# A change to a kernel

A Trainium2 kernel in raw Bass. Each change is traced through the code before it is run; then its result is given, and at the end why.

## The inputs

From the reference program:

~~~python
kernel_name = 'mk_sandwich_d1_jaxref_r8_7b3f67'
_drawn_inputs = setup_inputs
def setup_inputs(seed: int=0):
    np.random.seed(seed)
    _w = jnp.asarray
    def _L0_attn_setup():
        import jax, jax.numpy as jnp
        import numpy as np
        B, S, D, H, HD = (2, 256, 128, 16, 64)
        key = jax.random.key(seed)
        ks = jax.random.split(key, 5)
        sc = 1.0 / np.sqrt(D)
        return {'x': jax.random.normal(ks[0], (B, S, D), jnp.float32), 'Wq': jax.random.normal(ks[1], (D, H, HD), jnp.float32) * sc, 'bq': jnp.zeros((H, HD), jnp.float32), 'Wk': jax.random.normal(ks[2], (D, H, HD), jnp.float32) * sc, 'bk': jnp.zeros((H, HD), jnp.float32), 'Wv': jax.random.normal(ks[3], (D, H, HD), jnp.float32) * sc, 'bv': jnp.zeros((H, HD), jnp.float32), 'Wo': jax.random.normal(ks[4], (H, HD, D), jnp.float32) * (1.0 / np.sqrt(H * HD)), 'bo': jnp.zeros((D,), jnp.float32)}
    _L0_attn_in = _L0_attn_setup()
    def _L0_ffn_setup():
        import jax, jax.numpy as jnp
        import numpy as np
        D_MODEL, D_FF, RANK = (128, 512, 32)
        B, S = (4, 512)
        key = jax.random.key(seed)
        ks = jax.random.split(key, 7)
        return {'x': jax.random.normal(ks[0], (B, S, D_MODEL), dtype=jnp.float32), 'U1': jax.random.normal(ks[1], (D_MODEL, RANK), dtype=jnp.float32) * 0.02, 'V1': jax.random.normal(ks[2], (RANK, D_FF), dtype=jnp.float32) * 0.02, 'b1': jnp.zeros((D_FF,), dtype=jnp.float32), 'U2': jax.random.normal(ks[3], (D_FF, RANK), dtype=jnp.float32) * 0.02, 'V2': jax.random.normal(ks[4], (RANK, D_MODEL), dtype=jnp.float32) * 0.02, 'b2': jnp.zeros((D_MODEL,), dtype=jnp.float32)}
    _L0_ffn_in = _L0_ffn_setup()
    _d = {'L0_attn_x': _L0_attn_in['x'], 'L0_attn_Wq': _L0_attn_in['Wq'], 'L0_attn_bq': _L0_attn_in['bq'], 'L0_attn_Wk': _L0_attn_in['Wk'], 'L0_attn_bk': _L0_attn_in['bk'], 'L0_attn_Wv': _L0_attn_in['Wv'], 'L0_attn_bv': _L0_attn_in['bv'], 'L0_attn_Wo': _L0_attn_in['Wo'], 'L0_attn_bo': _L0_attn_in['bo'], 'L0_ffn_U1': _L0_ffn_in['U1'], 'L0_ffn_V1': _L0_ffn_in['V1'], 'L0_ffn_b1': _L0_ffn_in['b1'], 'L0_ffn_U2': _L0_ffn_in['U2'], 'L0_ffn_V2': _L0_ffn_in['V2'], 'L0_ffn_b2': _L0_ffn_in['b2']}
    _x0 = _d['L0_attn_x']
    _d['L0_attn_x'] = jax.random.normal(jax.random.fold_in(jax.random.key(seed), 1), (2, 2048, 128), dtype=_x0.dtype)
    del _x0
    return _d
def setup_inputs(seed=0):
    import zlib
    import numpy as np
    out = dict(_drawn_inputs(seed))
    spreads = {'L0_attn_bq': (0.0, 0.269),
     'L0_attn_bk': (0.0, 0.8),
     'L0_attn_bv': (0.0, 0.1),
     'L0_attn_bo': (0.0, 0.1),
     'L0_ffn_b1': (0.0, 0.408),
     'L0_ffn_b2': (0.0, 0.1)}
    factors = {'L0_ffn_U1': 8.0, 'L0_ffn_V1': 8.0, 'L0_ffn_U2': 3.36, 'L0_ffn_V2': 2.795}
    for name, (base, spread) in spreads.items():
        noise = np.random.default_rng([zlib.crc32(name.encode()), seed]).standard_normal(out[name].shape)
        drawn = base * np.exp(spread * noise) if base else spread * noise
        out[name] = jnp.asarray(drawn.astype(out[name].dtype))
    for name, factor in factors.items():
        out[name] = (out[name] * factor).astype(out[name].dtype)
    return out
~~~

## The kernel

This version passes the check below. Parts that the changes do not touch are left out, as marked.

~~~python
import concourse.bass as bass
from concourse import mybir
from contextlib import ExitStack
F32 = mybir.dt.float32
F32R = mybir.dt.float32r
ALU = mybir.AluOpType
ACT = mybir.ActivationFunctionType
AX = mybir.AxisListType
P = 128
B, S, D = 2, 2048, 128
H, HD = 16, 64
FF, RANK = 512, 32
EPS = 1e-5
PAIRS = H // 2
T = S // P
CH = 512
NC = S // CH
TC = CH // P
SCALE = float(HD) ** -0.5
UNITS = PAIRS * B
CHUNKS = UNITS * NC
STEPS = CHUNKS * T
DOUBLES = STEPS // 2
PER_CHUNK = T // 2
RING = 8
Q_RING = 4
SHARE, GROUP = 192, 4
LAST_SHARE = 384
LEAD = 22
# ... lines 30 to 47 stand in the diff
R1 = [469, 477, 485, 493, 501, 503, 508]
T1 = [470, 478, 486, 494, 502, 503, 508]
X1 = [471, 479, 487, 495, 503, 504, 509]
ST2 = [472, 480, 488, 496, 503, 505, 510]
R2 = [473, 481, 489, 497, 505, 506, 511]
# ... lines 53 to 59 left out
SPLIT = 3 * RANK
def keys_at(u, c, d):
    at = K_AT if u else FIRST_K_AT
    return (u + 1, at[c, d]) if (c, d) in at and u + 1 < UNITS else None
def keys_in(n):
    return keys_at(n // (PER_CHUNK * NC), n // PER_CHUNK % NC, n % PER_CHUNK) if n >= 0 else None
def values_at(u, c, d):
    if u == 0 and (c, d) in OWN_V_AT:
        return 0, *OWN_V_AT[c, d]
    at = V_AT if u else FIRST_V_AT
    return (u + 1, *at[c, d]) if (c, d) in at and u + 1 < UNITS else None
# ... lines 71 to 74 left out
def ffn_at(n, stage):
    return [g for g, at in enumerate(stage) if at == n]
def spare_banks():
    out = {}
    def use(*key):
        out[key] = f"r{len(out) % 3}"
    for n in range(DOUBLES):
        G, u, c, d = n // PER_CHUNK, n // (PER_CHUNK * NC), n // PER_CHUNK % NC, n % PER_CHUNK
        for st in (2 * n + LEAD, 2 * n + LEAD + 1):
            for h in range(2 if st < STEPS else 0):
                use("max", 2 * st + h)
        if keys_at(u, c, d):
            v, k = keys_at(u, c, d)
            use("K", v * NC + k)
        if values_at(u, c, d):
            v, t0, nt = values_at(u, c, d)
            use("V", v * T + t0)
        if d == Q_AT and G + 2 < CHUNKS:
# ... lines 93 to 98 stand in the diff
        if n == CENTRE_AT:
            use("U")
        for g in ffn_at(n, XT):
            use("xT", g)
        for g in ffn_at(n, P_AT):
            use("p", g)
        if d == L_AT and 0 < G <= CHUNKS - COLUMN_CHUNKS:
            use("L", G - 1)
        if n in COLUMNS_AT:
            use("L", COLUMNS_AT[n])
# ... lines 109 to 111 left out
    for k, key in enumerate(order):
        out[key] = ("r0", "r1", "r2", "o")[k % 4]
    return out
SPARE = spare_banks()
def build(nc, x, Wq, bq, Wk, bk, Wv, bv, Wo, bo, U1, V1, b1, U2, V2, b2, out):
    x_v = x.rearrange("b (t p) d -> p (b t) d", p=P)
    out_v = out.rearrange("b (t p) d -> p (b t) d", p=P)
    wq_v = Wq.rearrange("d (i h) k -> i d (h k)", h=2)
    wk_v = Wk.rearrange("d (i h) k -> i d (h k)", h=2)
    wv_v = Wv.rearrange("d (i h) k -> i d (h k)", h=2)
# ... lines 122 to 128 stand in the diff
            return ctx.enter_context(nc.sbuf_tensor(name, shape, dt))
        ident = sb("ident", [P, P])
        ones = sb("ones", [P, HD])
        m_all = sb("m_all", [P, 2, CH])
        xnT = sb("xnT", [P, B * S])
# ... lines 134 to 140 stand in the diff
        key_diff = sb("key_diff", [P, CH])
        kd_hi = sb("kd_hi", [P, 2, S], F32R)
        kd_lo = sb("kd_lo", [P, 2, S], F32R)
        q_hi = sb("q_hi", [P, Q_RING, CH], F32R)
        q_lo = sb("q_lo", [P, Q_RING, CH], F32R)
        v_sb = sb("v_sb", [P, 2, T, P])
        probs = sb("probs", [P, RING, 2, CH])
        total = sb("total", [P, 2, 2, CH])
        denom = sb("denom", [P, 2, CH])
# ... lines 150 to 163 left out
        bo_sb = sb("bo_sb", [P, D])
# ... lines 165 to 173 left out
        v2 = sb("v2", [P, D])
        b2r = sb("b2r", [P, D])
        xn = sb("xn", [P, 2, TC, D])
# ... lines 177 to 185 left out
        bank = {"s00": score_ps[0][:, 0, :], "s01": score_ps[0][:, 1, :], "s10": score_ps[1][:, 0, :],
                "s11": score_ps[1][:, 1, :], "r0": spare_ps[:, 0, :], "r1": spare_ps[:, 1, :], "r2": spare_ps[:, 2, :],
                "o": o_ps[:]}
        names = """half_ready ident_ready const_ready x_in0 x_in1 x_in2 x_in3 x_in4 x_in5 x_in6 x_in7 bo_in
            eps_added minus_mean stats_done mv_done rstd_done xn_done
# ... lines 191 to 202 stand in the diff
        f = {n: ctx.enter_context(nc.semaphore(n)) for n in f_names}
        g_in = [f["g_in0"], f["g_in1"]]
        out_dma = [f[f"out_dma{j}"] for j in range(4)]
        FFN_W_N = 16 * (3 + 3 + 1 + 1 + FF // P + 1)
# ... lines 207 to 209 left out
        hT = [v_sb[:, 0].rearrange("p t n -> p (t n)").rearrange("p (f n) -> p f n", f=FF // P),
# ... lines 211 to 223 left out
        def earlier_keys(c):
            if c == 0:
                return [(BACK, CH, key_flat[:, 0:BACK])]
            if c % 2:
                return [(0, CH, key_flat[:, BACK:BACK + CH])]
# ... lines 229 to 234 stand in the diff
        FIRST_V_BANK = "s10"
        FIRST_LATE_X = {13: 4, 15: 5, 17: 6, 18: 7}
        FIRST_MAX_BANKS = [("r0", "r1"), ("s00", "s01")] * (T // 2 + 1) + [("s10", "s11"), ("r0", "r1"), ("o", "r2"), ("r0", "r1")]
        def max_bank(n, h):
            return FIRST_MAX_BANKS[n][h] if n < LEAD else SPARE["max", 2 * n + h]
# ... lines 240 to 242 left out
        class Pe:
# ... lines 244 to 246 left out
            def take(self, name, kind, n):
                pe = self.pe
                was, k = self.user.get(name, (None, 0))
                if was == "xnT":
                    pe.wait_ge(s["xnT_done"], k + 1)
                elif was == "K" and k < NC:
                    pe.wait_ge(s["key_done"], k + 1)
                elif was == "Q" and k < 2:
                    pe.wait_ge(s["first_copied"], k + 1)
                elif was == "K":
                    pe.wait_ge(s["diff_done"], k + 1)
                elif was == "Q":
                    pe.wait_ge(s["q_split"], k - 1)
                elif was == "V":
                    pe.wait_ge(s["v_done"], k)
                elif was == "L":
                    pe.wait_ge(s["denom_copied"], k + 1)
                elif was == "Wo":
                    pe.wait_ge(s["y_done"], k + 1)
                elif was == "max":
                    pe.wait_ge(s["max_done"], k + 1)
                elif was == "o":
# ... lines 269 to 274 stand in the diff
                    pe.wait_ge(f["f_h"], k + 1)
                elif was is not None:
                    pe.wait_ge(f[{"xT": "f_xT", "p": "f_low", "q": "f_q", "z": "f_z"}[was]], k + 1)
                self.user[name] = (kind, n)
                return bank[name]
            def project_k(self, u, c, name=None):
                pe, b, slot = self.pe, u % B, u // B % 2
                ps = self.take(name or SPARE["K", u * NC + c], "K", u * NC + c)
                if c == 0:
                    pe.wait_ge(w_in[slot], W_DMA_N * (u // B // 2 + 1))
                if u < B:
                    pe.wait_ge(s["xnT_done"], u * NC + c + 1)
                cols = slice(b * S + c * CH, b * S + (c + 1) * CH)
                for h in range(2):
                    last = nc.tensor.matmul(ps[half(h), :], w_qkv[:, slot, 1, half(h)], xnT[:, cols], start=True, stop=True)
                last.then_inc(s["k_ps"], 1)
            def project_q(self, G, name=None):
                u, c = G // NC, G % NC
                b, slot = u % B, u // B % 2
                ps = self.take(name or SPARE["Q", G], "Q", G)
                cols = slice(b * S + c * CH, b * S + (c + 1) * CH)
                for h in range(2):
                    last = nc.tensor.matmul(ps[half(h), :], w_qkv[:, slot, 0, half(h)], xnT[:, cols], start=True, stop=True)
                last.then_inc(s["q_ps"], 1)
            def project_v(self, u, t0, nt, name=None):
                b, slot, at = u % B, u // B % 2, u * T + t0
                ps = self.take(name or SPARE["V", at], "V", at + nt)
                for t in range(nt):
                    for k in range(2):
                        at0 = b * S + (t0 + t) * P + k * HD
                        last = nc.tensor.matmul(ps[half(k), t * P:(t + 1) * P], xnT[:, at0:at0 + HD],
                                                w_qkv[:, slot, 2, :], start=True, stop=True)
                last.then_inc(s["v_ps"], nt)
            def max_pair(self, n):
                pe = self.pe
                G, qt, kc = max_step(n)
                u, b = G // NC, G // NC % B
                ps = [self.take(max_bank(n, h), "max", 2 * n + h) for h in range(2)]
# ... lines 313 to 316 left out
                for h in range(2):
                    last = nc.tensor.matmul(ps[h], q_hi[half(h), G % Q_RING, qt * P:(qt + 1) * P],
                                            k_hi[half(h), b, kc * CH:(kc + 1) * CH], start=True, stop=True)
                last.then_inc(s["max_ready"], 1)
            def scores(self, st):
                pe = self.pe
                G, kt, u, b, j = st // T, st % T, st // (T * NC), st // (T * NC) % B, st % 2
                if kt == 0 and G >= 2:
                    pe.wait_ge(s["q_split"], G - 1)
                elif kt == 0:
# ... lines 327 to 334 left out
                for h in range(2):
                    nc.tensor.matmul(score_ps[j][:, h, :], kd_hi[half(h), b, keys], q_hi[half(h), G % Q_RING, :],
                                     start=False, stop=False, skip_group_check=True)
                for h in range(2):
                    nc.tensor.matmul(score_ps[j][:, h, :], kd_hi[half(h), b, keys], q_lo[half(h), G % Q_RING, :],
                                     start=False, stop=False, skip_group_check=True)
                for h in range(2):
                    last = nc.tensor.matmul(score_ps[j][:, h, :], kd_lo[half(h), b, keys], q_hi[half(h), G % Q_RING, :],
                                            start=False, stop=True, skip_group_check=True)
                last.then_inc(s["score_ready"], 1)
            def values(self, st):
                pe = self.pe
                G, kt, u, b = st // T, st % T, st // (T * NC), st // (T * NC) % B
                if kt == 0:
                    self.take("o", "o", G)
                if u == 0 and kt % TC == 0:
                    pe.wait_ge(s["v_done"], kt + TC)
                elif st % (T * NC) == 0:
                    pe.wait_ge(s["v_done"], (u + 1) * T)
                pe.wait_ge(s["exp_done"], st + 1)
                for h in range(2):
                    last = nc.tensor.matmul(o_ps[half(h), :], v_sb[:, b, kt, half(h)], probs[:, st % RING, h, :],
                                            start=(kt == 0), stop=(kt == T - 1))
                last.then_inc(s["pv_done"], 1)
            def denominators(self, G):
                self.pe.wait_ge(s["sum_done"], (G + 1) * ADDS)
                self.pe.wait_ge(s["merge_done"], G + 1)
                ps = self.take(SPARE["L", G], "L", G)
                for h in range(2):
                    for k in range(2):
                        at = (2 * h + k) * 32
                        last = nc.tensor.matmul(ps[at:at + 32, 0:CH // 2], ones[:, 0:32],
                                                total[:, G % 2, h, k * (CH // 2):(k + 1) * (CH // 2)], start=True, stop=True)
                last.then_inc(s["denom_ps_ready"], 1)
            def column_denominators(self, G):
# ... lines 370 to 373 left out
                ps = self.take(SPARE["L", G], "L", G)
                for h in range(2):
                    for t in range(TC):
                        last = nc.tensor.matmul(ps[:, h * TC + t:h * TC + t + 1], total[:, G % 2, h, t * P:(t + 1) * P], ones[:, 0:1],
                                                start=True, stop=True)
                last.then_inc(s["denom_ps_ready"], 1)
            def head_projections(self, G):
                self.pe.wait_ge(s["o_copied"], G + 1)
                ps = [self.take(SPARE[f"Wo{h}", G], "Wo", G) for h in range(2)]
                for t in range(TC):
                    for h in range(2):
                        last = nc.tensor.matmul(ps[h][:, t * D:(t + 1) * D], o_sb[half(h), G % 2, t * P:(t + 1) * P],
                                                w_o[half(h), G // (B * NC) % 2, :], start=True, stop=True)
                last.then_inc(s["wo_ps_ready"], 1)
            def out_projection(self, G):
                self.pe.wait_ge(s["o_norm_done"], G + 1)
                ps = self.take(SPARE["Wo", G], "Wo", G)
                for t in range(TC):
                    for k in range(2):
                        at0 = t * P + k * HD
                        last = nc.tensor.matmul(ps[half(k), t * D:(t + 1) * D], o_sb[:, G % 2, at0:at0 + HD],
                                                w_o[:, G // (B * NC) % 2, :], start=True, stop=True)
                last.then_inc(s["wo_ps_ready"], 1)
            def transpose_x(self, g):
                ps = self.take(FIRST_XT_BANK[g], "xnT", g)
                self.pe.wait_ge(s["xn_done"], TC * (g + 1))
# ... lines 400 to 405 stand in the diff
                for k in range(2):
                    last = nc.tensor.matmul(ps[half(k), 0:SPLIT], ones[:], u1[:], start=True, stop=True)
                last.then_inc(f["f_u1_ps"], 1)
                self.user[SPARE["U",]] = "U", 0
            def xn_columns(self, g):
                self.pe.wait_ge(f["f_xn"], g + 1)
                ps = self.take(SPARE["xT", g], "xT", g)
                for t in range(TC):
                    last = nc.tensor.transpose(ps[:, t * P:(t + 1) * P], xn[:, g % 2, t, :], ident[:])
                last.then_inc(f["f_xT_ps"], 1)
            def low_rank(self, g):
# ... lines 417 to 419 left out
                ps = self.take(SPARE["p", g], "p", g)
                nc.tensor.matmul(ps[0:SPLIT, :], u1[:], xnT2[:, g % 2, :], start=True, stop=True).then_inc(f["f_p_ps"], 1)
            def hidden(self, g):
# ... lines 423 to 425 left out
                for k in range(FF // P):
                    ps = self.take(H_BANKS[k], "h", g * (FF // P) + k)
                    nc.tensor.matmul(ps, v1_split[:, k * P:(k + 1) * P], pT[g], start=True, stop=True).then_inc(f["f_h_ps"], 1)
            def second_rank(self, g):
                ps = self.take(SPARE["q", g], "q", g)
                for k in range(FF // P):
                    self.pe.wait_ge(f["f_h"], g * (FF // P) + k + 1)
                    last = nc.tensor.matmul(ps[k * RANK:(k + 1) * RANK, :], u2[:, k, :], hT[g % 2][:, k, :], start=True, stop=True)
                last.then_inc(f["f_q_ps"], 1)
            def outputs(self, g):
# ... lines 436 to 438 left out
                ps = self.take(SPARE["z", g], "z", g)
                for t in range(TC):
                    last = nc.tensor.matmul(ps[:, t * D:(t + 1) * D], q_parts[:, g % 2, t * P:(t + 1) * P], v2[:], start=True, stop=True)
                last.then_inc(f["f_z_ps"], 1)
        def pe_program(pe):
# ... lines 444 to 461 left out
            for n in range(7, LEAD):
# ... lines 463 to 465 left out
                if n == 10:
                    me.project_v(0, 0, TC, FIRST_V_BANK)
                if n in FIRST_LATE_X:
                    me.transpose_x(FIRST_LATE_X[n])
            for n in range(DOUBLES):
# ... lines 471 to 479 left out
                if values_at(u, c, d):
                    me.project_v(*values_at(u, c, d))
                if d == Q_AT and G + 2 < CHUNKS:
                    me.project_q(G + 2)
                if projected_at(G, d) is not None:
# ... lines 485 to 490 stand in the diff
                    me.xn_columns(g)
                for g in ffn_at(n, P_AT):
                    me.low_rank(g)
                if n:
# ... lines 495 to 534 left out
        def act_k(act, u, c, name=None):
            n = u * NC + c
            ps = bank[name or SPARE["K", n]]
# ... lines 538 to 540 left out
            nc.scalar.activation(k_hi[:, u % B, c * CH:(c + 1) * CH], ps, ACT.Identity,
                                 bias=b_qk[:, u // B % 2, 1:2]).then_inc(s["k_hi_done"], 1)
            if n >= 1:
                act.wait_ge(s["diff_done"], n)
            if c == 0:
                if u:
                    act.wait_ge(s["k_split"], n)
                nc.scalar.activation(key_diff[:, 0:BACK], ps[:, 0:BACK], ACT.Identity, bias=b_qk[:, u // B % 2, 1:2])
            nc.scalar.activation(key_f32[:, c % 2, :], ps, ACT.Identity, bias=b_qk[:, u // B % 2, 1:2]).then_inc(s["key_done"], 1)
        def act_k_high(act, u, c):
            n = u * NC + c
            act.wait_ge(s["diff_done"], n + 1)
# ... lines 553 to 558 stand in the diff
            if G >= Q_RING:
                act.wait_ge(s["score_ready"], (G - Q_RING + 1) * T)
            nc.scalar.activation(q_hi[:, G % Q_RING, :], ps, ACT.Identity,
                                 bias=b_qk[:, G // (B * NC) % 2, 0:1]).then_inc(s["q_hi_done"], 1)
        def act_seed(act, st):
# ... lines 564 to 566 left out
            elif st == 1:
# ... lines 568 to 571 left out
            nc.scalar.activation(score_ps[st % 2][:], m_all[:], ACT.Copy).then_inc(s["seed_done"], 1)
        def act_exp(act, st):
            act.wait_ge(s["score_ready"], st + 1)
            if st >= RING:
                was = st - RING
                G, kt = was // T, was % T
                act.wait_ge(s["pv_done"], was + 1)
                act.wait_ge(s["sum_done"], G * ADDS + max(kt, 1))
                act.wait_ge(s["part_done"], was // GROUP + 1)
            nc.scalar.activation(probs[:, st % RING], score_ps[st % 2][:], ACT.Exp, scale=SCALE).then_inc(s["exp_done"], 1)
        def act_o(act, G):
            act.wait_ge(s["pv_done"], (G + 1) * T)
            if G >= 2:
                act.wait_ge(s["wo_ps_ready"], G - 1)
            nc.scalar.activation(o_sb[:, G % 2], o_ps[:], ACT.Copy).then_inc(s["o_copied"], 1)
        def act_denom(act, G):
# ... lines 588 to 590 left out
            nc.scalar.activation(denom_4[:], bank[SPARE["L", G]][:, 0:CH // 2], ACT.Copy).then_inc(s["denom_copied"], 1)
        def act_t1(act, g):
            act.wait_ge(f["f_rs1"], g + 1)
            for t in range(TC):
                nc.scalar.activation(y_acc[:, g * TC + t, :], y_acc[:, g * TC + t, :], ACT.Identity,
                                     bias=ln_shift[:, g % 2, t:t + 1], scale=ln_rstd[:, g % 2, t:t + 1]).then_inc(f["f_t1"], 1)
        def act_xn_columns(act, g):
            if g == 0:
                act.wait_ge(f["ffn_w_in"], FFN_W_N)
                nc.scalar.activation(v1_split[:], v1_f32[:], ACT.Copy).then_inc(f["v1_high"], 1)
# ... lines 601 to 603 left out
            nc.scalar.activation(xnT2[:, g % 2, :], bank[SPARE["xT", g]], ACT.Copy).then_inc(f["f_xT"], 1)
        def act_low_rank(act, g):
            act.wait_ge(f["f_p_ps"], g + 1)
            act.wait_ge(s["score_ready"], (UNITS - 1) * NC * T)
            nc.scalar.activation(pT[g], bank[SPARE["p", g]][0:SPLIT, :], ACT.Copy).then_inc(f["f_p"], 1)
        def act_hidden(act, g):
            if g < 2:
                act.wait_ge(s["pv_done"], (UNITS - 1) * NC * T)
            else:
                act.wait_ge(f["f_q_ps"], g - 1)
            for k in range(FF // P):
                act.wait_ge(f["f_h_ps"], g * (FF // P) + k + 1)
                nc.scalar.activation(hT[g % 2][:, k, :], bank[H_BANKS[k]], ACT.Gelu_apprx_tanh, bias=b1c[:, k:k + 1]).then_inc(f["f_h"], 1)
        def act_second_rank(act, g):
# ... lines 618 to 620 left out
            nc.scalar.activation(q_parts[:, g % 2, :], bank[SPARE["q", g]], ACT.Copy).then_inc(f["f_q"], 1)
        def act_x(act, g):
            act.wait_ge(s["rstd_done"], g + 1)
            for t in range(TC):
                nc.scalar.activation(normalised_x(g)[:, t, :], y_acc[:, g * TC + t, :], ACT.Identity,
                                     bias=ln_shift[:, g, t:t + 1], scale=ln_rstd[:, g, t:t + 1]).then_inc(s["xn_done"], 1)
        def act_xnT(act, g):
            act.wait_ge(s["xnT_ps_ready"], g + 1)
            ps = bank[FIRST_XT_BANK[g]]
            nc.scalar.activation(xnT[:, g * CH:(g + 1) * CH], ps, ACT.Copy).then_inc(s["xnT_done"], 1)
        def act_copy_q(act, c, name):
            nc.scalar.activation(q_parts[:, c, :], bank[name], ACT.Identity, bias=b_qk[:, 0, 0:1]).then_inc(s["first_copied"], 1)
        def act_program(act):
# ... lines 634 to 642 left out
                if c + 1 < NC:
                    act_x(act, c + 1)
                act_k_high(act, 0, c - 1)
                act_k(act, 0, c, FIRST_K_BANK[c])
            act_q(act, 1, FIRST_Q_BANK[1])
# ... lines 648 to 653 stand in the diff
            act_xnT(act, 5)
            act_x(act, 7)
            act_xnT(act, 6)
            act_xnT(act, 7)
            act_seed(act, 0)
            act_seed(act, 1)
            for n in range(DOUBLES):
                G, u, c, d = n // PER_CHUNK, n // (PER_CHUNK * NC), n // PER_CHUNK % NC, n % PER_CHUNK
                last = n + 1 < DOUBLES and d == PER_CHUNK - 1
                act_exp(act, 2 * n)
                if last:
                    act_seed(act, 2 * n + 2)
# ... lines 666 to 671 stand in the diff
                    act_k_high(act, *keys_in(n - 1))
                if d == Q_AT and G + 2 < CHUNKS:
                    act_q(act, G + 2)
                for g in ffn_at(n, T1):
# ... lines 676 to 715 left out
        def normalise(dve, tiles, outs, slot, mv_sem, rstd_sem, out_sem, n):
            dve.wait_ge(mv_sem, n + 1)
            dve.wait_ge(rstd_sem, n + 1)
            for t in range(TC):
                nc.vector.tensor_scalar(outs[t], tiles[t], ln_mv[:, slot, t, 0:1], ln_rstd[:, slot, t:t + 1],
                                        ALU.subtract, ALU.mult).then_inc(out_sem, 1)
# ... lines 722 to 735 stand in the diff
            if n % T == 0 and h == 0 and G >= 2:
                dve.wait_ge(s["neg_max_done"], G - 1)
            nc.vector.reduce_max(max_part[:, G % 2, h, qt, kc:kc + 1], bank[max_bank(n, h)], AX.X).then_inc(s["max_done"], 1)
        def dve_neg_max(dve, G):
# ... lines 740 to 742 left out
            nc.vector.tensor_reduce(neg_max[:, G % 2, 0:2 * TC], max_part[:, G % 2].rearrange("p h q k -> p (h q) k"), AX.X, ALU.max,
                                    negate=True).then_inc(s["neg_max_done"], 1)
            dve.wait_ge(s["neg_max_done"], G + 1)
            if G >= 2:
                dve.wait_ge(s["m_out"], 64 * (G - 1))
            nc.vector.transpose(neg_rows[:, G % 2, :], neg_max[:, G % 2, :]).then_inc(s["neg_rows_done"], 1)
        def dve_k(dve, u, c, name=None):
            n = u * NC + c
            ps = bank[name or SPARE["K", n]]
            dve.wait_ge(s["key_done"], n + 1)
            dve.wait_ge(s["k_split"], n)
            for at, to, earlier in earlier_keys(c):
                ins = nc.vector.scalar_tensor_tensor(key_diff[:, at:to], ps[:, at:to], b_qk[:, u // B % 2, 1:2], earlier,
                                                     ALU.add, ALU.subtract)
            ins.then_inc(s["diff_done"], 1)
        def dve_q(dve, G, name=None):
            ps = bank[name or SPARE["Q", G]]
            dve.wait_ge(s["q_hi_done"], G + 1)
            nc.vector.scalar_tensor_tensor(q_lo[:, G % Q_RING, :], ps, b_qk[:, G // (B * NC) % 2, 0:1],
                                           q_hi[:, G % Q_RING, :].bitcast(F32), ALU.add, ALU.subtract).then_inc(s["q_split"], 1)
        def dve_part(dve, k):
# ... lines 764 to 767 left out
            at = k * GROUP % RING
            nc.vector.tensor_reduce(part_sum[:, k % (T // GROUP), 0:share(G)],
                                    probs[:, at:at + GROUP, 0, 0:share(G)].rearrange("p r n -> p n r"),
                                    AX.X, ALU.add).then_inc(s["part_done"], 1)
        def dve_merge(dve, G):
# ... lines 773 to 776 left out
            nc.vector.tensor_reduce(total[:, G % 2, 0, 0:share(G)], part_sum[:, 0:parts, 0:share(G)].rearrange("p g n -> p n g"),
                                    AX.X, ALU.add).then_inc(s["merge_done"], 1)
        def dve_last_tiles(dve):
            G = CHUNKS - 1
            so_far = total[:, G % 2, 0, 0:LAST_SHARE]
            for k in range(GROUP):
# ... lines 783 to 788 left out
                nc.vector.tensor_tensor(so_far, so_far, probs[:, st % RING, 0, 0:LAST_SHARE], ALU.add).then_inc(s["tile_added"], 1)
# ... lines 790 to 792 left out
        def norm(eng, G):
            eng.wait_ge(s["denom_dma"], 32 * (G + 1))
            eng.wait_ge(s["o_copied"], G + 1)
            eng.tensor_tensor(o_sb[:, G % 2], o_sb[:, G % 2], denom[:, G % 2], ALU.mult).then_inc(s["o_norm_done"], 1)
        def dve_y(dve, G):
            dve.wait_ge(s["wo_ps_ready"], G + 1)
            g = G // NC % B * NC + G % NC
# ... lines 800 to 806 stand in the diff
        def x1_tile(g):
            return y_acc[:, g * TC:(g + 1) * TC, :]
        def rows_of(tile):
            return [tile[:, t, :] for t in range(TC)]
        def dve_st1(dve, g):
            dve.wait_ge(s["y_done"], (PAIRS * B - B + g // NC) * NC + g % NC + 1)
# ... lines 813 to 815 left out
        def dve_centre(dve):
            dve.wait_ge(f["ffn_w_in"], FFN_W_N)
            dve.wait_ge(f["f_u1_ps"], 1)
            nc.vector.scalar_tensor_tensor(u1[:], bank[SPARE["U",]][:, 0:SPLIT], -1.0 / D, u1[:], ALU.mult, ALU.add).then_inc(f["f_u1"], 1)
# ... lines 820 to 831 left out
        def dve_x1(dve, g):
            dve.wait_ge(f["f_yn_late"], TC * (g - LATE_T1 + 1))
            dve.wait_ge(g_in[g % 2], 16 * (g // 2 + 1))
            nc.vector.tensor_tensor(x1_tile(g), x1_tile(g), xg[:, g % 2], ALU.add).then_inc(f["f_x1_late"], 1)
# ... lines 836 to 841 left out
        def over_rows(column):
            return column.unsqueeze(2).to_broadcast([P, TC, D])
        def dve_xn(dve, g):
# ... lines 845 to 847 left out
            nc.vector.tensor_tensor(xn[:, g % 2], x1_tile(g), over_rows(ln_rstd[:, 2 + g % 2, :]), ALU.mult).then_inc(f["f_xn"], 1)
        def dve_low(dve, g):
# ... lines 850 to 853 left out
            nc.vector.tensor_tensor(pT_low[g], bank[SPARE["p", g]][RANK:2 * RANK, :], pT_low[g].bitcast(F32),
                                    ALU.subtract).then_inc(f["f_low"], 1)
        def dve_z(dve, g):
# ... lines 857 to 859 left out
            nc.vector.tensor_tensor(z_tile(g), bank[SPARE["z", g]].rearrange("p (t d) -> p t d", t=TC),
                                    b2r[:].unsqueeze(1).to_broadcast([P, TC, D]), ALU.add).then_inc(f["f_z"], 1)
            dve.wait_ge(f["f_z"], g + 1)
            statistics(dve, rows_of(z_tile(g)), 4 + g, f["f_st3"], f["f_mv3"], g)
        def dve_out(dve, g):
            z = z_tile(g)
            dve.wait_ge(f["f_rs3"], g + 1)
            for t in range(TC):
                nc.vector.scalar_tensor_tensor(z[:, t, :], z[:, t, :], ln_rstd[:, 4 + g, t:t + 1], x1_tile(g)[:, t, :],
                                               ALU.mult, ALU.add).then_inc(f["f_out_late"], 1)
        def dve_columns(dve, G):
            dve.wait_ge(s["denom_ps_ready"], G + 1)
            nc.vector.reciprocal(recip_col[:, G % 2, :], bank[SPARE["L", G]][:, 0:2 * TC]).then_inc(s["denom_copied"], 1)
        def dve_head_y(dve, G):
# ... lines 874 to 876 left out
            for h in range(2):
                if h:
                    dve.wait_ge(s["y_half"], first + TC)
                for t in range(TC):
                    part = x1_tile(G // NC % B * NC + G % NC)[:, t, :]
                    ins = nc.vector.scalar_tensor_tensor(part, bank[SPARE[f"Wo{h}", G]][:, t * D:(t + 1) * D],
                                                         recip_col[:, G % 2, h * TC + t:h * TC + t + 1], part, ALU.mult, ALU.add)
# ... lines 884 to 886 left out
        def dve_program(dve):
            for g in range(NG):
                dve_x_statistics(dve, g)
            for n in range(LEAD):
                for h in range(2):
# ... lines 892 to 899 stand in the diff
                if more:
                    dve_max(dve, 2 * n + LEAD, 0)
                    dve_max(dve, 2 * n + LEAD, 1)
                for g in ffn_at(n, LOW):
# ... lines 904 to 908 left out
                if d == RECIP_AT and 0 < G <= CHUNKS - COLUMN_CHUNKS:
                    dve_recip(dve, G - 1)
                if more:
                    dve_max(dve, 2 * n + LEAD + 1, 0)
# ... lines 913 to 920 stand in the diff
                if d in part_at and (G or part_at[d] >= 0):
                    dve_part(dve, G * (T // GROUP) + part_at[d])
                if d == (0 if G == CHUNKS - 1 else MERGE_AT) and G:
                    dve_merge(dve, G - 1)
# ... lines 925 to 967 left out
        def pool_add(pool, st):
# ... lines 969 to 979 left out
            nc.gpsimd.tensor_tensor(others(total[:, G % 2], G), so_far, others(probs[:, st % RING], G), ALU.add).then_inc(s["sum_done"], 1)
        def first_diff(pool, c):
# ... lines 982 to 984 left out
            for at, to, earlier in earlier_keys(c):
                ins = nc.gpsimd.tensor_tensor(key_diff[:, at:to], key_f32[:, c % 2, at:to], earlier, ALU.subtract)
# ... lines 987 to 990 left out
        def pool_k_low(pool, u, c):
            pool.wait_ge(s["kd_hi_done"], u * NC + c + 1)
            cols = slice(c * CH, (c + 1) * CH)
            nc.gpsimd.tensor_tensor(kd_lo[:, u % B, cols], key_diff[:], kd_hi[:, u % B, cols].bitcast(F32), ALU.subtract).then_inc(s["k_split"], 1)
        def inverse_deviation(pool, slot, mv_ready, added, rstd_ready, n):
            pool.wait_ge(mv_ready, n + 1)
            nc.gpsimd.tensor_scalar(ln_var[:, slot, :], ln_mv[:, slot, :, 1], EPS, None, ALU.add).then_inc(added, 1)
            pool.wait_ge(added, n + 1)
            nc.gpsimd.tensor_tensor(ln_rstd[:, slot, :], ln_var[:, slot, :], minus_half[:], ALU.pow).then_inc(rstd_ready, 1)
        def pool_r1(pool, g):
# ... lines 1001 to 1003 left out
            elif g >= 2:
# ... lines 1005 to 1009 left out
            nc.gpsimd.tensor_scalar(ln_var[:, slot, :], ln_mv[:, slot, :, 1], EPS, None, ALU.add).then_inc(f["f_ep1"], 1)
            nc.gpsimd.tensor_scalar(ln_shift[:, slot, :], ln_mv[:, slot, :, 0], -1.0, None, ALU.mult).then_inc(f["f_nm1"], 1)
# ... lines 1012 to 1014 left out
            nc.gpsimd.tensor_tensor(ln_shift[:, slot, :], ln_shift[:, slot, :], ln_rstd[:, slot, :], ALU.mult).then_inc(f["f_rs1"], 1)
        def pool_x1(pool, g):
# ... lines 1017 to 1021 left out
            nc.gpsimd.tensor_tensor(x1_tile(g), x1_tile(g), xg[:, g % 2], ALU.add).then_inc(f["f_x1"], 1)
# ... lines 1023 to 1026 left out
        def pool_r3(pool, g):
            inverse_deviation(pool, 4 + g, f["f_mv3"], f["f_ep3"], f["f_rs3"], g)
        def pool_scale(pool, g):
            pool.wait_ge(f["f_rs3"], g + 1)
            nc.gpsimd.tensor_tensor(z_tile(g), z_tile(g), over_rows(ln_rstd[:, 4 + g, :]), ALU.mult).then_inc(f["f_zn"], 1)
# ... lines 1032 to 1037 stand in the diff
            nc.gpsimd.memset(ident[:], 0.0).then_inc(s["ident_ready"], 1)
            pool.wait_ge(s["ident_ready"], 1)
            nc.gpsimd.affine_select(out=ident[:], in_=ident[:], compare_op=ALU.not_equal, fill=1.0, base=0,
                                    pattern=[[-1, P]], channel_multiplier=1).then_inc(s["const_ready"], 1)
            nc.gpsimd.memset(ones[:], 1.0).then_inc(s["const_ready"], 1)
            nc.gpsimd.memset(neg_max[:], 0.0).then_inc(s["const_ready"], 1)
            def first_rstd(g):
                slot = g
                pool.wait_ge(s["mv_done"], g + 1)
                nc.gpsimd.tensor_scalar(ln_var[:, slot, :], ln_mv[:, slot, :, 1], EPS, None, ALU.add).then_inc(s["eps_added"], 1)
                nc.gpsimd.tensor_scalar(ln_shift[:, slot, :], ln_mv[:, slot, :, 0], -1.0, None, ALU.mult).then_inc(s["minus_mean"], 1)
# ... lines 1049 to 1051 left out
                nc.gpsimd.tensor_tensor(ln_shift[:, slot, :], ln_shift[:, slot, :], ln_rstd[:, slot, :], ALU.mult).then_inc(s["rstd_done"], 1)
# ... lines 1053 to 1059 left out
                first_diff(pool, c)
                if c == 2:
                    first_rstd(5)
            first_low_q(pool, 1)
# ... lines 1064 to 1069 stand in the diff
                    norm(pool, G - 1)
                for g in ffn_at(n, X1):
                    pool_x1(pool, g)
                for g in ffn_at(n, R1):
                    pool_r1(pool, g)
# ... lines 1075 to 1097 left out
        def weights(queue, i):
            if i >= 2:
                done = (i - 1) * B * NC
                queue.wait_ge(s["k_split"], done)
                queue.wait_ge(s["q_split"], done - 2)
                queue.wait_ge(s["v_done"], done * TC)
                queue.wait_ge(s["wo_ps_ready"], done)
# ... lines 1105 to 1111 stand in the diff
            sp.wait_ge(s["neg_rows_done"], G + 1)
            if G >= 2:
                sp.wait_ge(m_dma[G % 2], 16 * (G // 2))
            for b in range(P // 32):
                sp.dma_start(m_dram[G % 2, :, b * 32:(b + 1) * 32], neg_rows[b * 32:b * 32 + 2 * TC, G % 2, :]).then_inc(s["m_out"], 16)
        def sp_m_back(sp, G):
# ... lines 1118 to 1120 left out
            sp.dma_start(m_all[:].rearrange("p h n -> p (h n)"),
                         m_dram[G % 2].rearrange("r n -> (r n)").partition_broadcast(P)).then_inc(m_dma[G % 2], 16)
        def sp_denom_out(sp, G):
            sp.wait_ge(s["denom_copied"], G + 1)
            sp.dma_start(denom_col[:], denom_4[0:P:32, :]).then_inc(s["col_dma"], 16)
        def sp_denom_back(sp, G):
            sp.wait_ge(s["recip_done"], G + 1)
            sp.dma_start(denom_dram.rearrange("h (p n) -> (h p) n", p=HD), denom_col[:]).then_inc(s["scratch_dma"], 16)
# ... lines 1129 to 1134 stand in the diff
            thirds = [slice(k * RANK, (k + 1) * RANK) for k in range(3)]
            for k in thirds:
                sp.dma_start(u1[:, k], U1).then_inc(f["ffn_w_in"], 16)
                sp.dma_start(v1_f32[k, :], V1).then_inc(f["ffn_w_in"], 16)
            sp.dma_start(b1c[:], b1.rearrange("(f p) -> p f", p=P), allow_slow_non_contiguous=True).then_inc(f["ffn_w_in"], 16)
# ... lines 1140 to 1142 left out
            sp.dma_start(b2r[:], b2.partition_broadcast(P)).then_inc(f["ffn_w_in"], 16)
# ... lines 1144 to 1151 left out
                sp.wait_ge(f["f_out"], g + 1)
            else:
                sp.wait_ge(f["f_out_late"], TC * (g - FIN + 1))
            sp.dma_start(out_v[:, g * TC:(g + 1) * TC, :], z_tile(g)).then_inc(out_dma[g % 4], 16)
        def sp_program(sp):
# ... lines 1157 to 1162 stand in the diff
                G, u, c, d = n // PER_CHUNK, n // (PER_CHUNK * NC), n // PER_CHUNK % NC, n % PER_CHUNK
                if u % B == 0 and c == 2 and d == WEIGHTS_AT and u // B + 1 < PAIRS:
                    weights(sp, u // B + 1)
                if n == DOUBLES - 2 * NC * PER_CHUNK:
                    sp_ffn_weights(sp)
# ... lines 1168 to 1215 left out
~~~

## The check

Each version is built for the chip and then run in the instruction-level simulator with its race detector on. The run must end, and the outputs must be finite and agree with the reference within bounds. A version can fail by a data race, a semaphore race, a deadlock, NaN or inf, wrong values, a read of memory that it has not written, or a refusal by the build. The simulator fills memory that was never written with NaN and refuses most reads of bytes that still belong to an earlier tile.

## Change 1, to the kernel above

~~~diff
--- before.py
+++ after.py
@@ -30,18 +30,19 @@
 BACK = 2 * P
 ADDS = T - 1
 K_AT = {(0, 4): 0, (1, 0): 1, (1, 4): 2, (2, 0): 3}
-V_AT = {(0, 7): (0, 2), (1, 7): (2, 2), (2, 4): (4, 2), (2, 7): (6, 2), (3, 0): (8, 3), (3, 4): (11, 3), (3, 7): (14, 2)}
+V_AT = {(0, 6): (0, 4), (1, 6): (4, 4), (2, 6): (8, 4), (3, 6): (12, 4)}
 MERGE_AT, L_AT, DENOM_OUT_AT, RECIP_AT, NEG_MAX_AT, NORM_AT = 2, 3, 4, 5, 4, 7
 Q_AT, M_OUT_AT, M_BACK_AT = 2, 4, 5
 PART_AT = {3: 0, 5: 1, 6: 2, 1: -1}
 WO_AT = 1
+BIAS_AT = 3
 COLUMN_CHUNKS = 3
 COLUMNS_AT = {8 * (CHUNKS - 2) + 3: CHUNKS - 3, 8 * (CHUNKS - 1) + 1: CHUNKS - 2}
 HEADS_AT = {8 * (CHUNKS - 2) + 5: CHUNKS - 3, 8 * (CHUNKS - 1) + 2: CHUNKS - 2}
 LAST_PART_AT = {0: -1, 2: 0, 4: 1, 6: 2}
 WEIGHTS_AT = 2
 FIRST_K_AT = {(1, 0): 0, (1, 4): 1, (2, 0): 2, (2, 4): 3}
-FIRST_V_AT = {(2, 7): (0, 4), (3, 0): (4, 4), (3, 4): (8, 4), (3, 7): (12, 4)}
+FIRST_V_AT = {(1, 6): (0, 4), (2, 6): (4, 4), (3, 4): (8, 4), (3, 6): (12, 4)}
 OWN_V_AT = {(0, 0): (4, 4), (0, 1): (8, 4), (0, 2): (12, 4)}
 NG = B * NC
 ST1 = [468, 476, 484, 492, 500, 502, 507]
@@ -93,6 +94,8 @@
             use("Q", G + 2)
         if projected_at(G, d) is not None:
             use("Wo", projected_at(G, d))
+        if n == BIAS_AT:
+            use("bias")
         if n in HEADS_AT:
             use("Wo0", HEADS_AT[n])
             use("Wo1", HEADS_AT[n])
@@ -122,7 +125,8 @@
     wo_v = Wo.rearrange("(i h) k m -> i (h k) m", h=2)
     bq_v = bq.rearrange("(i h) k -> i (h k)", h=2)
     bk_v = bk.rearrange("(i h) k -> i (h k)", h=2)
-    bv_v = bv.rearrange("(i h) k -> i (h k)", h=2)
+    bv_v = bv.rearrange("(i h) k -> (h k) i", h=2)
+    wo_rows = Wo.rearrange("(i h) k m -> (h k) i m", h=2)
     ctx = ExitStack()
     with ctx:
         def sb(name, shape, dt=F32):
@@ -134,7 +138,7 @@
         y_acc = sb("y_acc", [P, B * T, D])
         w_qkv = sb("w_qkv", [P, 2, 3, P])
         b_qk = sb("b_qk", [P, 2, 2])
-        b_v = sb("b_v", [P, 2, P])
+        b_v = sb("b_v", [P, PAIRS])
         w_o = sb("w_o", [P, 2, D])
         k_hi = sb("k_hi", [P, 2, S], F32R)
         key_f32 = sb("key_f32", [P, 2, CH])
@@ -191,12 +195,12 @@
             xnT_ps_ready xnT_done first_copied first_split w_in0 w_in1 k_ps q_ps v_ps k_hi_done key_done diff_done kd_hi_done q_hi_done k_split q_split v_done
             m_out m_dma0 m_dma1 seed_done score_ready exp_done pv_done sum_done part_done merge_done tile_added denom_ps_ready
             denom_copied col_dma recip_done scratch_dma recip_col_done y_half denom_dma o_copied o_norm_done wo_ps_ready y_done max_ready max_done
-            neg_max_done neg_rows_done""".split()
+            neg_max_done neg_rows_done bias_in bias_scaled bias_ps bias_done""".split()
         s = {n: ctx.enter_context(nc.semaphore(n)) for n in names}
         x_in = [s[f"x_in{g}"] for g in range(NG)]
         w_in = [s["w_in0"], s["w_in1"]]
         m_dma = [s["m_dma0"], s["m_dma1"]]
-        W_DMA_N = 7 * 16
+        W_DMA_N = 6 * 16
         f_names = """v1_high v1_split f_low f_u1_ps f_u1 f_wst f_wmv f_wc f_ep1 f_nm1 f_ep2 f_ep3 ffn_w_in g_in0 g_in1 f_st1 f_mv1 f_rs1 f_t1 f_yn_late f_x1 f_x1_late f_st2 f_mv2
             f_rs2 f_xn f_xT_ps f_xT f_p_ps f_p f_h_ps f_h f_q_ps f_q f_z_ps f_z f_st3 f_mv3 f_rs3 f_zn f_out f_out_late
             out_dma0 out_dma1 out_dma2 out_dma3""".split()
@@ -229,6 +233,7 @@
             return [(0, BACK, key_flat[:, 2 * CH - BACK:2 * CH]), (BACK, CH, key_flat[:, 0:BACK])]
         def half(h):
             return slice(h * HD, (h + 1) * HD)
+        bias_rows = denom[:].rearrange("p h (i m) -> p (h i) m", m=D)
         FIRST_XT_BANK = ["o", "s10"] * 2 + ["o"] * 4
         FIRST_K_BANK = ["s11", "r2"] * 2
         FIRST_Q_BANK = ["r2", "s11"]
@@ -269,6 +274,8 @@
                     pe.wait_ge(s["o_copied"], k + 1)
                 elif was == "exp":
                     pe.wait_ge(s["exp_done"], k + 1)
+                elif was == "bias":
+                    pe.wait_ge(s["bias_done"], 1)
                 elif was == "U":
                     pe.wait_ge(f["f_u1"], 1)
                 elif was == "h":
@@ -400,6 +407,12 @@
                 for t in range(TC):
                     last = nc.tensor.transpose(ps[:, t * P:(t + 1) * P], normalised_x(g)[:, t, :], ident[:])
                 last.then_inc(s["xnT_ps_ready"], 1)
+            def bias(self):
+                self.pe.wait_ge(s["bias_scaled"], 4)
+                ps = self.take(SPARE["bias",], "bias", 0)
+                for k in range(2):
+                    last = nc.tensor.matmul(ps[half(k), 0:D], ones[:], bias_rows[:, 0, :], start=True, stop=True)
+                last.then_inc(s["bias_ps"], 1)
             def centre(self):
                 self.pe.wait_ge(f["ffn_w_in"], FFN_W_N)
                 ps = self.take(SPARE["U",], None, 0)
@@ -485,6 +498,8 @@
                     me.out_projection(projected_at(G, d))
                 if n in HEADS_AT:
                     me.head_projections(HEADS_AT[n])
+                if n == BIAS_AT:
+                    me.bias()
                 if n == CENTRE_AT:
                     me.centre()
                 for g in ffn_at(n, XT):
@@ -553,6 +568,13 @@
             if u >= 2 and c == 0:
                 act.wait_ge(s["score_ready"], (u - 1) * NC * T)
             nc.scalar.activation(kd_hi[:, u % B, c * CH:(c + 1) * CH], key_diff[:], ACT.Copy).then_inc(s["kd_hi_done"], 1)
+        def act_v(act, u, t0, nt, name=None):
+            at = u * T + t0
+            act.wait_ge(s["v_ps"], at + nt)
+            if u >= 2 and t0 == 0:
+                act.wait_ge(s["pv_done"], (u - 1) * NC * T)
+            nc.scalar.activation(v_sb[:, u % B, t0:t0 + nt, :].rearrange("p t n -> p (t n)"), bank[name or SPARE["V", at]][:, 0:nt * P],
+                                 ACT.Copy).then_inc(s["v_done"], nt)
         def act_q(act, G, name=None):
             ps = bank[name or SPARE["Q", G]]
             act.wait_ge(s["q_ps"], G + 1)
@@ -648,6 +670,7 @@
             act_copy_q(act, 1, FIRST_Q_BANK[1])
             act_k_high(act, 0, NC - 1)
             act_x(act, 4)
+            act_v(act, 0, 0, TC, FIRST_V_BANK)
             act_x(act, 5)
             act_xnT(act, 4)
             act_x(act, 6)
@@ -666,6 +689,8 @@
                 act_exp(act, 2 * n + 1)
                 if last:
                     act_seed(act, 2 * n + 3)
+                if values_at(u, c, d):
+                    act_v(act, *values_at(u, c, d))
                 if keys_at(u, c, d):
                     act_k(act, *keys_at(u, c, d))
                 if keys_in(n - 1):
@@ -722,14 +747,10 @@
         def dve_x_statistics(dve, g):
             dve.wait_ge(x_in[g], 16)
             statistics(dve, [y_acc[:, g * TC + t, :] for t in range(TC)], g, s["stats_done"], s["mv_done"], g)
-        def dve_v(dve, u, t0, nt, name=None):
-            at = u * T + t0
-            dve.wait_ge(s["v_ps"], at + nt)
-            if u >= 2 and t0 == 0:
-                dve.wait_ge(s["pv_done"], (u - 1) * NC * T)
-            nc.vector.tensor_tensor(v_sb[:, u % B, t0:t0 + nt, :],
-                                    bank[name or SPARE["V", at]][:, 0:nt * P].rearrange("p (t n) -> p t n", t=nt),
-                                    b_v[:, u // B % 2, :].unsqueeze(1).to_broadcast([P, nt, P]), ALU.add).then_inc(s["v_done"], nt)
+        def dve_bias(dve):
+            dve.wait_ge(s["bo_in"], 16)
+            dve.wait_ge(s["bias_ps"], 1)
+            nc.vector.tensor_tensor(bo_sb[:], bank[SPARE["bias",]][:, 0:D], bo_sb[:], ALU.add).then_inc(s["bias_done"], 1)
         def dve_max(dve, n, h):
             G, qt, kc = max_step(n)
             dve.wait_ge(s["max_ready"], n + 1)
@@ -800,7 +821,7 @@
             part = y_acc[:, g * TC:(g + 1) * TC, :]
             so_far = part
             if G < B * NC:
-                dve.wait_ge(s["bo_in"], 16)
+                dve.wait_ge(s["bias_done"], 1)
                 dve.wait_ge(s["xn_done"], TC * (g + 1))
                 so_far = bo_sb[:].unsqueeze(1).to_broadcast([P, TC, D])
             nc.vector.tensor_tensor(part, bank[SPARE["Wo", G]].rearrange("p (t n) -> p t n", t=TC), so_far, ALU.add).then_inc(s["y_done"], 1)
@@ -892,8 +913,6 @@
                     dve_max(dve, n, h)
                 if n == T - 1:
                     dve_neg_max(dve, 0)
-                if n == T:
-                    dve_v(dve, 0, 0, TC, FIRST_V_BANK)
             for n in range(DOUBLES):
                 G, u, c, d = n // PER_CHUNK, n // (PER_CHUNK * NC), n // PER_CHUNK % NC, n % PER_CHUNK
                 more = 2 * n + LEAD < STEPS
@@ -913,8 +932,8 @@
                     dve_max(dve, 2 * n + LEAD + 1, 1)
                 if d == NEG_MAX_AT and G + 1 < CHUNKS:
                     dve_neg_max(dve, G + 1)
-                if values_at(u, c, d):
-                    dve_v(dve, *values_at(u, c, d))
+                if n == BIAS_AT + 1:
+                    dve_bias(dve)
                 if projected_at(G, d) is not None:
                     dve_y(dve, projected_at(G, d))
                 part_at = LAST_PART_AT if G == CHUNKS - 1 else PART_AT
@@ -1032,6 +1051,13 @@
         def pool_out(pool, g):
             pool.wait_ge(f["f_zn"], g + 1)
             nc.gpsimd.tensor_tensor(z_tile(g), z_tile(g), x1_tile(g), ALU.add).then_inc(f["f_out"], 1)
+        def pool_bias(pool):
+            pool.wait_ge(s["bias_in"], 32)
+            nc.gpsimd.tensor_tensor(bias_rows, bias_rows, b_v[:].unsqueeze(2).to_broadcast([P, PAIRS, D]), ALU.mult).then_inc(s["bias_scaled"], 1)
+            for k, count in enumerate((4, 2, 1)):
+                pool.wait_ge(s["bias_scaled"], k + 1)
+                nc.gpsimd.tensor_tensor(bias_rows[:, 0:count, :], bias_rows[:, 0:count, :], bias_rows[:, count:2 * count, :],
+                                        ALU.add).then_inc(s["bias_scaled"], 1)
         def pool_program(pool):
             nc.gpsimd.memset(minus_half[:], -0.5).then_inc(s["half_ready"], 1)
             pool.wait_ge(s["half_ready"], 1)
@@ -1064,6 +1090,7 @@
             pool_k_low(pool, 0, NC - 1)
             first_rstd(6)
             first_rstd(7)
+            pool_bias(pool)
             for n in range(DOUBLES):
                 G, u, c, d = n // PER_CHUNK, n // (PER_CHUNK * NC), n // PER_CHUNK % NC, n % PER_CHUNK
                 if d == NORM_AT and 0 < G <= CHUNKS - COLUMN_CHUNKS:
@@ -1105,7 +1132,7 @@
             j = i % 2
             for dst, src in ((w_qkv[:, j, 1, :], wk_v[i]), (b_qk[:, j, 1:2], bk_v[i].unsqueeze(1)),
                              (w_qkv[:, j, 0, :], wq_v[i]), (b_qk[:, j, 0:1], bq_v[i].unsqueeze(1)),
-                             (w_qkv[:, j, 2, :], wv_v[i]), (b_v[:, j, :], bv_v[i].partition_broadcast(P)),
+                             (w_qkv[:, j, 2, :], wv_v[i]),
                              (w_o[:, j, :], wo_v[i])):
                 queue.dma_start(dst, src).then_inc(w_in[j], 16)
         def sp_m_out(sp, G):
@@ -1129,6 +1156,8 @@
             sp.wait_ge(s["scratch_dma"], 16 * (G + 1))
             if G >= 2:
                 sp.wait_ge(s["o_norm_done"], G - 1)
+            elif G == 0:
+                sp.wait_ge(s["bias_ps"], 1)
             for h in range(2):
                 sp.dma_start(denom[half(h), G % 2, :], denom_dram[h].partition_broadcast(HD)).then_inc(s["denom_dma"], 16)
         def sp_ffn_weights(sp):
@@ -1157,6 +1186,8 @@
             for g in range(NG):
                 sp.dma_start(y_acc[:, g * TC:(g + 1) * TC, :], x_v[:, g * TC:(g + 1) * TC, :]).then_inc(x_in[g], 16)
             sp.dma_start(bo_sb[:], bo.partition_broadcast(P)).then_inc(s["bo_in"], 16)
+            sp.dma_start(bias_rows, wo_rows).then_inc(s["bias_in"], 16)
+            sp.dma_start(b_v[:], bv_v, allow_slow_non_contiguous=True).then_inc(s["bias_in"], 16)
             sp_m_out(sp, 0)
             sp_m_back(sp, 0)
             for n in range(DOUBLES):
~~~

### Trace

1. Hunks in order.
- V_AT and FIRST_V_AT are rescheduled, and BIAS_AT = 3 is added.
- `spare_banks` gains `use("bias")`.
- `bv_v` is re-laid, `wo_rows` is new, and `b_v` becomes [P, 8].
- Four semaphores are added. W_DMA_N goes from 112 to 96.
- `bias_rows` is a view of `denom`.
- `take` gains a "bias" case. `bias()` is added on PE and called at n == 3.
- `act_v` replaces `dve_v`, and its calls move to ACT.
- `dve_bias` is called at n == 4, and `dve_y` waits for `bias_done`.
- `pool_bias` is added.
- The weights list loses one DMA. `sp_denom_back` gains a wait, and SP issues two new loads.

2. Is the algebra right? Softmax rows sum to 1, so bv adds the sum over heads of bv·Wo to every output row, and that can be folded into bo. `wo_rows` is [128, 8, 128]. `bias_rows` is denom's 2×512 floats read as 8×128. `b_v` has value (h k) on the partition and i along the row. Pool multiplies, then adds 4, 2 and 1 rows, leaving the sum over i in row 0. `ones[:]` is [128, 64], so the two matmuls put the partition sum on partitions 0-63 and 64-127. The values are right.

3. Are the counts right? The weights list now has k, bk, q, bq, wv and wo: six DMAs, 96, which matches. `bias_scaled` receives 1 + 3 = 4, and Pool waits for 1, 2 and 3 before each add, so the in-place tree is ordered on the eight cores. PE waits for 4. `bias_in` receives 32 from two DMAs and is waited at 32, the full count. `bo_in` is waited inside `dve_bias`.

4. Could `denom` be overwritten while PE still reads row 0? Row 0 lies in denom[:, 0]. `sp_denom_back(0)` waits `bias_ps` ≥ 1. The G = 1 writes come later on the same SP program, behind that wait. Every Pool read and write precedes `bias_scaled` 4, hence `bias_ps`. Closed by `sp.wait_ge(s["bias_ps"], 1)`.

5. Do the V copies cover all tiles? V_AT gives 0-3, 4-7, 8-11 and 12-15, and so does FIRST_V_AT. Unit 0 has tiles 0-3 in s10 and OWN_V_AT for the rest. `v_done` rises by 4 each time, and `take` waits `v_done` ≥ at + nt. For u ≥ 2, t0 == 0 at c = 0, d = 6 of unit u-1 waits `pv_done` ≥ (u-1)·64, which is all of unit u-2, long issued. ACT may read PSUM and write fp32 SBUF.

6. Does the first V copy block anything? PE issues it at n = 10 of the lead loop. The next printed user of s10 is FIRST_MAX_BANKS[18]. ACT copies after `act_x(4)` and before `act_xnT(4)`, whose transpose is issued at PE n = 13, so ACT needs nothing later than n = 10 there. Fine.

7. Which bank does the bias get? The index is len(out) % 3, counted from n = 0.
- n = 0: max 22 and 23 take 0-3, V takes 4.
- n = 1: max 24 and 25 take 5-8, V takes 9.
- n = 2: max 26 and 27 take 10-13, V 14, Q 15.
- n = 3: max 28 and 29 take 16-19. `projected_at` is not shown; if it gives nothing for G = 0, bias takes 20, r2.

After `use("bias")` in n = 3 the printed rules add nothing. HEADS_AT is late, L needs 0 < G, and the XT and P stages belong to the FFN, whose printed lists lie near 470 and up. CENTRE_AT's value is not shown. At n = 4: max(30,0) is 21 = r0, max(30,1) is 22 = r1, and max(31,0) is 23 = r2. Whatever index bias has, the third key after it shares its bank, and that key is max step 31, half 0.

8. Who frees that bank? `max_pair(31)` calls `take`, finds user ("bias", 0), and emits `pe.wait_ge(s["bias_done"], 1)` ahead of its matmuls and of its `max_ready` increment. The only increment of `bias_done` is in `dve_bias`.

9. Where does DVE stand? In iteration n = 4, `more` is true, and the printed order is dve_max(30,0), dve_max(30,1), the middle block, dve_max(31,0), dve_max(31,1), dve_neg_max(1), and only then `if n == BIAS_AT + 1: dve_bias(dve)`. dve_max(31,0) begins with `dve.wait_ge(s["max_ready"], n + 1)`, that is ≥ 32. The 32nd increment is the one in `max_pair(31)`.

So PE waits for `bias_done`, which DVE reaches only after `max_ready` 32, which PE cannot give. The vector queue is strict FIFO, so `dve_bias` cannot overtake.

10. Could the left-out PE lines escape this? PE's lead loop ends at step 21, and the main loop then matches `spare_banks`, two steps per iteration, so 30 and 31 belong to n = 4 and `bias()` to n = 3. If the iteration's max pairs stood after `bias()`, step 28 half 1 (index 17, also r2) would meet the same wait one iteration earlier, which is worse. Only issuing step 31 before `bias()` would escape, and nothing printed suggests a third pair per iteration. The `order` remap in the left-out lines hands out four banks including "o", which is the accumulator's bank while chunks run, so it can only concern the tail.

11. Was the old V consumer in the same danger? `dve_v` ran in its producer's own iteration n, after that iteration's maxima. The next reuse came at n + 1, with DVE already past it. The bias consumer sits one iteration later than its producer and behind the second max pair, which is the difference. The moved `act_v` calls do not have it: ACT waits on none of these maxima between its exp and the copy.

12. Weighing: arithmetic, counts and the `denom` reuse hold. The cycle PE `max_pair(31)` → `bias_done` → DVE `dve_max(31,0)` → `max_ready` 32 does not depend on timing and comes before any output. The forecast is a hang in the first chunk; the residual doubt is the left-out PE order and bank remap.

Verdict before the run: it deadlocks (chance of passing: 6 in 100).

### Result

The version deadlocked.

~~~text
DeadlockException: Deadlock detected!
simulate(): machine quiescent with 9 timeline(s) still parked — deadlock:
  Core 0: PE waits for DVE, DVE waits for PE.
  Core 0: PE is stuck at I-18191 (EventSemaphore, just before kernel.py:325): bias_done (Sem165) is 0 and must be >= 1. DVE I-11761 (TensorTensor, kernel.py:753) would add 1, but comes 5 instructions after I-11752, where DVE is stuck.
  Core 0: DVE is stuck at I-11752 (TensorReduce, kernel.py:759): max_ready (Sem158) is 31 and must be >= 32. PE I-18193 (Matmult, kernel.py:325) would add 1, but comes 2 instructions after I-18191, where PE is stuck; 992 more instructions would add to it.
  Core 0: SP is stuck at I-71 (DMACopy, kernel.py:1143): neg_rows_done (Sem161) is 1 and must be >= 2. DVE I-11758 (StreamTranspose, kernel.py:769) would add 1, but comes 3 instructions after I-11752, where DVE is stuck; 62 more instructions would add to it.
  Core 0: ACT is stuck at I-4816 (EventSemaphore, just before kernel.py:603): score_ready (Sem139) is 10 and must be >= 11. PE I-18211 (Matmult, kernel.py:349) would add 1, but comes 15 instructions after I-18191, where PE is stuck; 1013 more instructions would add to it.
  Core 0: PL is stuck at I-1364 (EventSemaphore, just before kernel.py:999): exp_done (Sem140) is 10 and must be >= 11. ACT I-4818 (Activation, kernel.py:603) would add 1, b
~~~

## Trying a fix

Steps 8 and 9 found this fault: PE holds at `bias_done` 0 before `max_pair(31)`, and DVE holds at `max_ready` 31 of 32, ahead of `dve_bias`. The bias must be consumed in its producer's iteration, before the maxima of n = 4.

~~~diff
--- before.py
+++ after.py
@@ -933,5 +933,5 @@
                 if d == NEG_MAX_AT and G + 1 < CHUNKS:
                     dve_neg_max(dve, G + 1)
-                if n == BIAS_AT + 1:
+                if n == BIAS_AT:
                     dve_bias(dve)
                 if projected_at(G, d) is not None:
~~~

At n = 3 DVE reads the bias bank after maxima 28 and 29, before asking for `max_ready` 31 or 32. PE's `bias()` needs `bias_scaled` 4, which Pool gives before its main loop from two early loads, so no new cycle shows. DVE now waits for `bias_ps` before `dve_part(0)`, which is needed only by the exponential of step 8. The remaining risk is the unseen PE order and later faults of the rescheduled V copies or the shifted tail banks. Chance of passing: 84 in 100.

The patched version passed the check.

The pass confirms that `dve_bias` in iteration 3 breaks the cycle. The check ran the left-out lines as well, but their order cannot be traced from the printed text, and the patched version was not run on a chip. The patch cures the fault and keeps the whole change; it gives up one iteration of slack between `bias()` and its consumer. The cause's "must be consumed in its producer's iteration" is too strong: by the printed lines, in iteration 4 any place ahead of `dve_max(dve, 2 * n + LEAD + 1, 0)` would also free the bank in time. The try's "needed only by the exponential of step 8" is too narrow: in `act_exp` steps 8 to 11 all wait for `part_done` ≥ 1, and step 8 is the first of them.

## Why change 1 failed

The deciding rule comes from the code: the consumer that frees a rotating bank must precede, in its own queue, any wait on work that retakes the bank. Before the change no bias used these banks. In the main loop `dve_v` copied in its producer's iteration, and the first V copy, from s10, stood at lead step 16, ahead of the maxima of step 18 that retake s10. The Trainium skill's page "PSUM — Partial Sum Buffer" says that the ScalarE and VectorE queues are strict FIFO, and its page "Debugging Trainium Hangs" lists unsatisfiable semaphore waits as a usual cause of a hang. From these a chip would be expected to hang too.

The trace in hindsight. Steps 8 and 9 decided it, and they hold.

Step 7 rested on the unseen `projected_at` and `CENTRE_AT` for index 20, though its point that the third key after the bias shares its bank holds for any index. Step 10 guessed at left-out PE lines; the result settles that step 31 is issued after the bias take. Step 11 is false for one call: PE issued the first V projection at lead step 10, and `dve_v(dve, 0, 0, TC, FIRST_V_BANK)` ran at lead step 16, not in its producer's iteration. It was safe because it still preceded DVE's wait for step 18, so a consumer in a later iteration is not by itself the fault. The patched version supports steps 2 to 6 in the simulator: the folded bias, the counts, the `denom` reuse and the V copies on ACT.

To carry over. When a change adds a user to a rotating set of PSUM banks, find the next key on the same bank and check that the consumer which frees it stands, in its own engine's order, before that engine's wait for the work that retakes the bank.
